# A change to a kernel

A Trainium2 kernel in Tile. Each change is traced through the code before it is run; then its result is given, and at the end why.

## The inputs

From the reference program:

~~~python
kernel_name = 'mk_perceiver_d2_seqx_r2_9d626f'
~~~

The reference program's inputs, by name, type and shape:

~~~text
x: float32 [8, 64, 512]
ctx_1024: float32 [8, 1601, 512]
mask_BxS2_bk0: bool [8, 1601]
L0_xattn_wq: float32 [512, 512]
L0_xattn_bq: float32 [512]
L0_xattn_wk: float32 [512, 512]
L0_xattn_bk: float32 [512]
L0_xattn_wv: float32 [512, 512]
L0_xattn_bv: float32 [512]
L0_xattn_wo: float32 [512, 512]
L0_xattn_bo: float32 [512]
L0_attn_Wq: float32 [16, 32, 32]
L0_attn_Wp: float32 [512, 512]
L0_attn_bp: float32 [512]
L0_ffn_gate_w: float32 [64, 512]
L0_ffn_gate_bias: float32 [64]
L0_ffn_Wg: float32 [64, 352, 512]
L0_ffn_Wu: float32 [64, 352, 512]
L0_ffn_Wd: float32 [64, 512, 352]
L0_ffn_Sg: float32 [704, 512]
L0_ffn_Su: float32 [704, 512]
L0_ffn_Sd: float32 [512, 704]
L1_xattn_Wq: float32 [512, 512]
L1_xattn_bq: float32 [512]
L1_xattn_Wkv: float32 [512, 1024]
L1_xattn_bkv: float32 [1024]
L1_xattn_Wo: float32 [512, 512]
L1_xattn_bo: float32 [512]
L1_attn_Wq: float32 [512, 512]
L1_attn_Wk: float32 [512, 512]
L1_attn_Wv: float32 [512, 512]
L1_attn_Wo: float32 [512, 512]
L1_attn_bo: float32 [512]
L1_ffn_rhs: float32 [512, 512]
~~~

## The kernel

This version passes the check below. Parts that the changes do not touch are left out, as marked.

~~~python
import math
from contextlib import ExitStack
import concourse.bass as bass
import concourse.tile as tile
from concourse import bass_isa, mybir
from concourse.masks import make_identity
from concourse._compat import with_exitstack
F32 = mybir.dt.float32
F32R = mybir.dt.float32r
BF16 = mybir.dt.bfloat16
F16 = mybir.dt.float16
I32 = mybir.dt.int32
U8 = mybir.dt.uint8
AF = mybir.ActivationFunctionType
ALU = mybir.AluOpType
AX = mybir.AxisListType
P = 128
B, S, D = 8, 64, 512
S2 = 1601
KEYS = 1608
H, HD = 16, 32
NT = B * S // P
NC = D // P
E, I = 64, 352
I_CHUNKS = ((0, 128), (128, 128), (256, 96))
NG, GS, TOPK_GROUP, TOPK = 8, 8, 4, 8
MAX_TILES = B * S * TOPK // P + E - 1
TILE_GROUPS = (56, 64, 80, MAX_TILES)
ROUTED_SCALE = 2.5
NEG = -1.0e30
MAGIC = 12582912.0
LN_EPS = 1e-5
INV_SQRT_HD = 1.0 / math.sqrt(HD)
KEY_CHUNKS = tuple((k, 256) for k in range(0, 1280, 256)) + ((1280, KEYS - 1280),)
KEY_TILES = tuple((k, min(P, KEYS - k)) for k in range(0, KEYS, P))
SCORE_CHUNK = KEYS // 4
NKT = len(KEY_TILES)
# ... lines 38 to 40 left out
def perceiver(
    ctx: ExitStack,
    tc: tile.TileContext,
    x,
# ... lines 45 to 67 left out
):
    nc = tc.nc
    const = ctx.enter_context(tc.tile_pool(name="const", bufs=1))
    brow = ctx.enter_context(tc.tile_pool(name="brow", bufs=2))
    small = ctx.enter_context(tc.tile_pool(name="small", bufs=4))
    dram = ctx.enter_context(tc.tile_pool(name="dram", bufs=1, space=bass.MemoryType.DRAM))
    ps = ctx.enter_context(tc.tile_pool(name="ps", bufs=4, space=bass.MemoryType.PSUM))
    ps2 = ctx.enter_context(tc.tile_pool(name="ps2", bufs=2, space=bass.MemoryType.PSUM))
    def bank(name, shape=(P, 512)):
        return ps.tile(list(shape), F32, tag="mm", name=name)
    def two_banks(name):
        return ps2.tile([P, 2, 512], F32, tag="half", name=name)
    turn = [0]
    def evacuate(dst, src):
        turn[0] ^= 1
        if turn[0]:
            nc.vector.tensor_copy(dst, src)
        else:
            nc.scalar.copy(dst, src)
    xs = []
    for t in range(NT):
        xt = const.tile([P, D], F32, tag=f"x{t}", name=f"x{t}")
        nc.sync.dma_start(out=xt, in_=x[t * P : (t + 1) * P, :])
        xs.append(xt)
    biasT = const.tile([P, 4, NC], F32, tag="biasT", name="biasT")
    nc.sync.dma_start(out=biasT, in_=bias_t)
    ident = const.tile([P, P], F32, tag="ident", name="ident")
    make_identity(nc, ident)
    eps = const.tile([P, 1], F32, tag="eps", name="eps")
    nc.gpsimd.memset(eps, LN_EPS)
    causal = const.tile([P, S], F32, tag="causal", name="causal")
    upper = const.tile([P, S], F32, tag="upper", name="upper")
# ... lines 100 to 111 left out
    before = const.tile([P, NG, NG], F32, tag="before", name="before")
# ... lines 113 to 118 left out
        fill=0.0,
# ... lines 120 to 122 left out
    yT = const.tile([P, NC, NT * P], F32, tag="yT", name="yT")
    def attention_pools(stack, layer):
        wp = stack.enter_context(tc.tile_pool(name=f"weights{layer}", bufs=4))
        qp = stack.enter_context(tc.tile_pool(name=f"q{layer}", bufs=1))
        q = qp.tile([P, NC, B, 2, S], F32, tag="qbd", name=f"qbd{layer}")
        nc.gpsimd.memset(q.rearrange("p c b h q -> p (c b h q)"), 0.0)
        return wp, q
    o_dram = dram.tile([MAX_TILES, P, D], F32, name="o_dram")
    n_sure = TILE_GROUPS[0]
    def clear_slots():
        with tc.tile_pool(name="zeros", bufs=1) as zp:
            z = zp.tile([P, D], F32, tag="z", name="z")
            nc.gpsimd.memset(z, 0.0)
            nc.sync.dma_start(
                out=o_dram[n_sure:].rearrange("j p d -> p j d"),
                in_=z.unsqueeze(1).to_broadcast([P, MAX_TILES - n_sure, D]),
            )
    def load_w(src, name):
        t = wpool.tile([P, NC, D], F32, tag="w", name=name)
        nc.sync.dma_start(out=t, in_=src.rearrange("(c p) n -> p c n", p=P))
        return t
    def load_row(i, name):
        t = brow.tile([P, D], F32, tag="brow", name=name)
        nc.sync.dma_start(out=t, in_=bias_r[i : i + 1, :].partition_broadcast(P))
        return t
    def layernorm(name, row_pool=None, both=False):
        mv = small.tile([P, NT, 2], F32, tag="mv", name=f"mv_{name}")
        for t in range(NT):
            st = small.tile([P, nc.vector.BN_STATS_DIM], F32, tag="bnst", name=f"st_{name}{t}")
            nc.vector.bn_stats(st, xs[t])
            nc.vector.bn_aggr(mv[:, t, :], st)
        rstd = small.tile([P, NT], F32, tag="rstd", name=f"rstd_{name}")
        nc.scalar.activation(rstd, mv[:, :, 1], AF.Sqrt, bias=eps, scale=1.0)
        nc.vector.reciprocal(rstd, rstd)
        rows = []
        stack = ExitStack()
        ypool = row_pool or stack.enter_context(tc.tile_pool(name=f"y_{name}", bufs=2))
        for t in range(NT):
            y = ypool.tile(
                [P, D], F32, tag="y", name=f"y_{name}{t}", bufs=NT if row_pool else 2
            )
            nc.vector.tensor_scalar(
                y, xs[t], mv[:, t, 0:1], rstd[:, t : t + 1], ALU.subtract, ALU.mult
            )
            rows.append(y)
            if row_pool is None or both:
                pt = bank(f"yTp_{name}{t}", (P, NC, P))
                for c in range(NC):
                    nc.tensor.transpose(pt[:, c, :], y[:, c * P : (c + 1) * P], ident)
                evacuate(yT[:, :, t * P : (t + 1) * P], pt)
        stack.close()
        return rows
    def put_q(psum, c, bias):
        for i in range(4):
            r = slice(32 * i, 32 * i + 32)
            dst = qbd[r, c, :, i % 2, :]
            src = psum[r, :].rearrange("p (b q) -> p b q", b=B)
            if bias is None:
                evacuate(dst, src)
            elif i % 2:
                nc.vector.tensor_scalar(dst, src, bias[r, c : c + 1], None, ALU.add)
            else:
                nc.scalar.activation(dst, src, AF.Identity, bias=bias[r, c : c + 1], scale=1.0)
    def project_T(w, srcT, c, name):
        p = bank(name)
        for k in range(NC):
            nc.tensor.matmul(
                p,
                lhsT=w[:, k, c * P : (c + 1) * P],
                rhs=srcT[:, k, :],
                start=(k == 0),
                stop=(k == NC - 1),
            )
        return p
    def project(w, srcT, t, name):
        p = bank(name)
        for k in range(NC):
            nc.tensor.matmul(
                p,
                lhsT=srcT[:, k, t * P : (t + 1) * P],
                rhs=w[:, k, :],
                start=(k == 0),
                stop=(k == NC - 1),
            )
        return p
    def add_bias_to_x(row):
        for t in range(NT):
            nc.gpsimd.tensor_tensor(xs[t], xs[t], row, ALU.add)
    def short_attention(pool, kT, vs, scale, masked, w_out, name):
        for t in range(NT):
# ... lines 213 to 227 left out
            pr = pool.tile([P, 16, S], F32, tag="pr", name=f"pr_{name}{t}", bufs=2)
# ... lines 229 to 233 left out
            mx = small.tile([P, 16], F32, tag="mx", name=f"mx_{name}{t}")
# ... lines 235 to 239 left out
            sm = small.tile([P, 16], F32, tag="sm", name=f"sm_{name}{t}")
# ... lines 241 to 243 left out
            prT = pool.tile([P, 2, NC, P], F32, tag="prT", name=f"prT_{name}{t}", bufs=2)
# ... lines 245 to 266 left out
            oT = pool.tile([P, NC, P], F32, tag="oT", name=f"oT_{name}{t}", bufs=2)
# ... lines 268 to 274 left out
    with ExitStack() as stack:
        wpool, qbd = attention_pools(stack, 0)
        pool = stack.enter_context(tc.tile_pool(name="att0", bufs=1))
        w_k = load_w(w0k, "w0k")
        cT = pool.tile([P, NC, B * S], F32, tag="cT", name="cT")
# ... lines 280 to 289 left out
        kT = pool.tile([P, NC, B * S], F32, tag="kT", name="kT0", bufs=2)
# ... lines 291 to 295 left out
        vs = []
        for t in range(NT):
            p = project(w_v, cT, t, f"v0p{t}")
            v = pool.tile([P, D], F32, tag="v", name=f"v0_{t}", bufs=2 * NT)
# ... lines 300 to 307 left out
        w_q = wpool.tile([P, NC, P], F32, tag="bd", name="a0q", bufs=1)
# ... lines 309 to 317 left out
        kT = pool.tile([P, NC, B * S], F32, tag="kT", name="kT1", bufs=2)
# ... lines 319 to 323 left out
        vs = []
        for t in range(NT):
# ... lines 326 to 334 left out
            v = pool.tile([P, D], F32, tag="v", name=f"v1_{t}", bufs=2 * NT)
# ... lines 336 to 339 left out
    with tc.tile_pool(name="moe", bufs=2) as pool, tc.tile_pool(name="route", bufs=2) as rt:
        gate = pool.tile([P, NC, E], F32, tag="gate", name="gate", bufs=1)
        nc.sync.dma_start(out=gate, in_=gate_wT.rearrange("(c p) e -> p c e", p=P))
        gbias = pool.tile([P, E], F32, tag="gbias", name="gbias", bufs=1)
        nc.sync.dma_start(out=gbias, in_=gate_bias.partition_broadcast(P))
        def load_expert(e, name):
            at = bass.ds(e, 1)
            w = pool.tile([P, 2 * NC * I + 2 * D], F32, tag="we", name=f"we{name}", bufs=3)
            nc.sync.dma_start(out=w, in_=we0[at].rearrange("o p n -> (o p) n"))
            w2 = pool.tile([96, D], F32, tag="we2", name=f"we2{name}", bufs=3)
            nc.sync.dma_start(out=w2, in_=we1[at].rearrange("o p n -> (o p) n"))
            g = w[:, 0 : NC * I].rearrange("p (c n) -> p c n", c=NC)
            u = w[:, NC * I : 2 * NC * I].rearrange("p (c n) -> p c n", c=NC)
            d = [w[:, 2 * NC * I : 2 * NC * I + D], w[:, 2 * NC * I + D :], w2]
            return g, u, d
        shared = [load_expert(E + i, f"s{i}") for i in range(2)]
        rows = layernorm("n2", pool, True)
        y_dram = dram.tile([NT * P, D], F32, name="y_dram")
        for t in range(NT):
            nc.sync.dma_start(out=y_dram[t * P : (t + 1) * P, :], in_=rows[t])
        iota_r = pool.tile([P, P], F32, tag="iota_r", name="iota_r", bufs=1)
# ... lines 361 to 363 left out
        token = pool.tile([P, NT], F32, tag="token", name="token", bufs=1)
# ... lines 365 to 367 left out
        ones = pool.tile([P, P], F32, tag="ones", name="ones", bufs=1)
        nc.gpsimd.memset(ones, 1.0)
        earlier = pool.tile([P, P], F32, tag="earlier", name="earlier", bufs=1)
# ... lines 371 to 381 left out
        for t in range(NT):
# ... lines 383 to 391 left out
            scores = rt.tile([P, E], F32, tag="scores", name=f"scores{t}")
            nc.scalar.activation(scores, pl[:, 0:E], AF.Sigmoid)
            choice = rt.tile([P, NG, GS], F32, tag="choice", name=f"choice{t}")
            choice_f = choice.rearrange("p g j -> p (g j)")
            nc.vector.tensor_tensor(choice_f, scores, gbias, ALU.add)
            top = rt.tile([P, NG, 8], F32, tag="top", name=f"top{t}")
            for g in range(NG):
                nc.vector.max(top[:, g, :], choice[:, g, :])
            gsum = rt.tile([P, NG], F32, tag="gsum", name=f"gsum{t}")
# ... lines 401 to 403 left out
            better = rt.tile([P, NG, NG], F32, tag="better", name=f"better{t}")
            equal = rt.tile([P, NG, NG], F32, tag="equal", name=f"equal{t}")
# ... lines 406 to 409 left out
            gmask = rt.tile([P, NG], F32, tag="gmask", name=f"gmask{t}")
# ... lines 411 to 416 left out
            best = rt.tile([P, 8], F32, tag="best", name=f"best{t}")
            nc.vector.max(best, choice_f)
            rest = rt.tile([P, E], F32, tag="rest", name=f"rest{t}")
# ... lines 420 to 422 left out
            sel = pool.tile([P, E], F32, tag="sel", name=f"sel{t}", bufs=NT)
            nc.vector.tensor_tensor(sel, rest, choice_f, ALU.not_equal)
            rw = pool.tile([P, E], F32, tag="rw", name=f"rw{t}", bufs=NT)
            nc.vector.tensor_tensor(rw, sel, scores, ALU.mult)
            den = rt.tile([P, 1], F32, tag="den", name=f"den{t}")
# ... lines 428 to 438 left out
        begun = rt.tile([E, NT], F32, tag="begun", name="begun")
# ... lines 440 to 443 left out
        n_tiles = rt.tile([E, 1], F32, tag="n_tiles", name="n_tiles")
# ... lines 445 to 450 left out
        upto = rt.tile([E, 1], F32, tag="upto", name="upto")
        nc.vector.tensor_copy(upto, pe[0:E, 0:1])
        passed = pool.tile([E, MAX_TILES + 1], F32, tag="passed", name="passed", bufs=1)
# ... lines 454 to 461 left out
        meta = pool.tile([1, MAX_TILES + 1], I32, tag="meta", name="meta", bufs=1)
# ... lines 463 to 468 left out
        lead = rt.tile([E, P], F32, tag="lead", name="lead")
# ... lines 470 to 474 left out
        base = pool.tile([P, E], F32, tag="base", name="base", bufs=1)
        nc.vector.tensor_scalar(base, pb[:, 0:E], float(P), 1.0, ALU.mult, ALU.add)
        slot = pool.tile([P, NT, TOPK], I32, tag="slot", name="slot", bufs=1)
        share = pool.tile([P, NT, TOPK], F32, tag="share", name="share", bufs=1)
        ptab = bank("ptab")
        for t in range(NT):
# ... lines 481 to 489 left out
            key = rt.tile([P, E], F32, tag="key", name=f"key{t}")
            nc.vector.tensor_tensor(key, pp[:, 0:E], base, ALU.add)
            nc.vector.tensor_tensor(key, key, chosen[t], ALU.mult)
            s8 = rt.tile([P, TOPK], F32, tag="s8", name=f"s8_{t}")
            nc.vector.max(s8, key)
            match = pool.tile([P, TOPK, E], F32, tag="match", name=f"match{t}")
# ... lines 496 to 506 left out
            jr = rt.tile([P, 2, TOPK], I32, tag="jr", name=f"jr{t}")
            nc.vector.tensor_scalar(jr[:, 0, :], slot[:, t, :], 7, None, ALU.logical_shift_right)
            nc.vector.tensor_scalar(jr[:, 1, :], slot[:, t, :], P - 1, None, ALU.bitwise_and)
            jrf = rt.tile([P, 2, TOPK], F32, tag="jrf", name=f"jrf{t}")
            nc.vector.tensor_copy(jrf, jr)
            in_row = pool.tile([P, TOPK, P], F16, tag="in_row", name=f"in_row{t}")
# ... lines 513 to 518 left out
            in_tile = pool.tile([P, TOPK, MAX_TILES], F16, tag="in_tile", name=f"in_tile{t}")
# ... lines 520 to 534 left out
        table = pool.tile([P, MAX_TILES], I32, tag="table", name="table", bufs=1)
        nc.vector.tensor_copy(table, ptab[:, 0:MAX_TILES])
        acc = [two_banks(f"acc{i}") for i in range(2)]
        def up_shared(i, hT):
            wg, wu, _ = shared[i]
            for ic, (i0, n) in enumerate(I_CHUNKS):
# ... lines 541 to 551 left out
                sg = pool.tile([P, NT * P], F32, tag="sgs", name=f"sgs{i}_{ic}")
                nc.scalar.activation(sg[0:n, :], pg[0:n, :], AF.Silu)
                nc.vector.tensor_tensor(hT[0:n, ic, :], pu[0:n, :], sg[0:n, :], ALU.mult)
        def down_shared(i, hT):
            for t in range(NT):
                for ic, (_, n) in enumerate(I_CHUNKS):
                    nc.tensor.matmul(
                        acc[t // 2][:, t % 2, :],
                        lhsT=hT[0:n, ic, t * P : (t + 1) * P],
                        rhs=shared[i][2][ic][0:n, :],
                        start=(i == 0 and ic == 0),
                        stop=(i == 1 and ic == 2),
                    )
        hTs = []
        for i in range(2):
            hTs.append(pool.tile([P, 3, NT * P], F32, tag="hTs", name=f"hTs{i}"))
# ... lines 568 to 575 left out
        def fetch(j):
            e = nc.sync.value_load(meta[0:1, j : j + 1], min_val=0, max_val=E - 1)
            loaded[j] = load_expert(e, f"_{j}")
            xg = pool.tile([P, D], F32, tag="xg", name=f"xg{j}", bufs=4)
            nc.gpsimd.indirect_dma_start(
                out=xg,
                out_offset=None,
                in_=y_dram,
                in_offset=bass.IndirectOffsetOnAxis(ap=table[:, j : j + 1], axis=0),
            )
            xgs[j] = xg
        xTs = {}
        hs = {}
        def turn_x(j):
            pt = bank(f"xTp{j}", (P, NC, P))
            for c in range(NC):
                nc.tensor.transpose(pt[:, c, :], xgs[j][:, c * P : (c + 1) * P], ident)
            xTs[j] = pool.tile([P, NC, P], F32, tag="xT", name=f"xT{j}")
            nc.vector.tensor_copy(xTs[j], pt)
            del xgs[j]
        def up(j):
# ... lines 597 to 607 left out
            sg = pool.tile([P, I], F32, tag="sg", name=f"sg{j}")
            nc.scalar.activation(sg, gu[:, 0, 0:I], AF.Silu)
            h = pool.tile([P, I], F32, tag="h", name=f"h{j}")
# ... lines 611 to 613 left out
        def turn_h(j):
            pt = bank(f"hTp{j}", (P, 3, P))
            for ic, (i0, n) in enumerate(I_CHUNKS):
                nc.tensor.transpose(pt[0:n, ic, :], hs[j][:, i0 : i0 + n], ident)
            hT = pool.tile([P, 3, P], F32, tag="hT", name=f"hT{j}")
            nc.scalar.copy(hT[:, 0:2, :], pt[:, 0:2, :])
            nc.scalar.copy(hT[0:96, 2, :], pt[0:96, 2, :])
            hs[j] = hT
        def down(j):
# ... lines 623 to 631 left out
            o = pool.tile([P, D], F32, tag="o", name=f"o{j}", bufs=3)
            evacuate(o, po)
            nc.sync.dma_start(out=o_dram[j], in_=o)
            del hs[j], loaded[j]
        def tiles(j0, j1, ready):
            n = ready
            turn_x(j0)
# ... lines 639 to 653 left out
        with tc.manual_schedule(engines=in_order):
            fetch(0)
            tiles(0, TILE_GROUPS[0], 1)
        for j0, j1 in zip(TILE_GROUPS, TILE_GROUPS[1:]):
            with tc.If(count > j0), tc.manual_schedule(engines=in_order):
                fetch(j0)
                tiles(j0, j1, 1)
        for t in range(NT):
            for k in range(TOPK):
                og = pool.tile([P, D], F32, tag="og", name=f"og{t}_{k}", bufs=4)
                nc.gpsimd.indirect_dma_start(
                    out=og,
                    out_offset=None,
                    in_=o_dram.rearrange("j p d -> (j p) d"),
                    in_offset=bass.IndirectOffsetOnAxis(ap=slot[:, t, k : k + 1], axis=0),
                )
                nc.vector.scalar_tensor_tensor(
                    xs[t], og, share[:, t, k : k + 1], xs[t], ALU.mult, ALU.add
                )
    k_dram = dram.tile([B, NC, P, KEYS], F32, name="k_dram")
    v_dram = dram.tile([B, KEYS, D], F32, name="v_dram")
    with ExitStack() as stack:
        kv = stack.enter_context(tc.tile_pool(name="kv", bufs=2))
        pool = stack.enter_context(tc.tile_pool(name="att1", bufs=2))
        def split(dst_hi, dst_lo, src, low_engine):
            nc.scalar.copy(dst_hi, src)
            low_engine.tensor_tensor(dst_lo, src, dst_hi, ALU.subtract)
        w_parts = []
        for i in range(2):
            parts = [kv.tile([P, NC, D], F32R, tag=f"w{i}{h}", name=f"w1kv{i}{h}", bufs=1) for h in "hl"]
            for k in range(NC):
                raw = kv.tile([P, NC, 256], F32, tag="ctx", name=f"w1kv{i}_{k}", bufs=1)
                raw = raw.rearrange("p c n -> p (c n)")[:, 0:D]
                nc.sync.dma_start(out=raw, in_=w1kv[k * P : (k + 1) * P, i * D : (i + 1) * D])
                split(parts[0][:, k, :], parts[1][:, k, :], raw, nc.vector)
            w_parts.append(parts)
        (wk_hi, wk_lo), (wv_hi, wv_lo) = w_parts
        def project_chunk(b, i):
            k0, n = KEY_CHUNKS[i]
            raw, hi, lo = (
                kv.tile([P, NC, n], t, tag=f"ctx{g}", name=f"ctx{g}{b}_{i}", bufs=1 if g == "" else 2)
                for g, t in (("", F32), ("h", F32R), ("l", F32R))
            )
            nc.sync.dma_start(
                out=raw, in_=ctxT[b, :, k0 : k0 + n].rearrange("(c p) k -> p c k", p=P)
            )
            split(hi, lo, raw, nc.gpsimd)
            kst = kv.tile([P, NC, n], F32, tag="kst", name=f"kst{b}_{i}", bufs=1)
            for c in range(NC):
                p = bank(f"k{b}_{i}_{c}")
                cs = slice(c * P, c * P + P)
                for k in range(NC):
                    for m, (w, x_) in enumerate(((wk_hi, hi), (wk_hi, lo), (wk_lo, hi))):
                        nc.tensor.matmul(
                            p[:, 0:n],
                            lhsT=w[:, k, cs],
                            rhs=x_[:, k, :],
                            start=(k == 0 and m == 0),
                            stop=(k == NC - 1 and m == 2),
                        )
                nc.scalar.activation(
                    kst[:, c, :], p[:, 0:n], AF.Identity, bias=biasT[:, BT_BK1, c : c + 1], scale=1.0
                )
            nc.sync.dma_start(
                out=k_dram[b, :, :, k0 : k0 + n].rearrange("c p k -> p c k"), in_=kst
            )
            nt = (n + P - 1) // P
            vst = kv.tile([P, nt, D], F32, tag="vst", name=f"vst{b}_{i}", bufs=1)
            for j in range(nt):
                o = j * P
                rows = min(P, n - o)
                p = bank(f"v{b}_{i}_{j}")
                for k in range(NC):
                    for m, (x_, w) in enumerate(((hi, wv_hi), (hi, wv_lo), (lo, wv_hi))):
                        nc.tensor.matmul(
                            p[0:rows, :],
                            lhsT=x_[:, k, o : o + rows],
                            rhs=w[:, k, :],
                            start=(k == 0 and m == 0),
                            stop=(k == NC - 1 and m == 2),
                        )
                evacuate(vst[0:rows, j, :], p[0:rows, :])
            full = n // P
            nc.sync.dma_start(
                out=v_dram[b, k0 : k0 + full * P, :].rearrange("(j p) n -> p j n", p=P),
                in_=vst[:, 0:full, :],
            )
            if full < nt:
                nc.sync.dma_start(
                    out=v_dram[b, k0 + full * P : k0 + n, :], in_=vst[0 : n - full * P, full, :]
                )
        fold = pool.tile([P, 64], F32, tag="fold", name="fold", bufs=1)
        nc.vector.tensor_tensor(fold, ident[:, 0:64], ident[:, 64:P], ALU.add)
        q_hi, q_lo = [], []
        for i in range(2):
            h = pool.tile([P, 8, 2, S], F32R, tag=f"q_hi{i}", name=f"q_hi{i}", bufs=1)
            nc.gpsimd.memset(h.rearrange("p a h q -> p (a h q)").bitcast(F32), 0.0)
            l = pool.tile([P, NC, 2, S], F32R, tag=f"q_lo{i}", name=f"q_lo{i}", bufs=1)
            nc.gpsimd.memset(l.rearrange("p a h q -> p (a h q)").bitcast(F32), 0.0)
            q_hi.append(h)
            q_lo.append(l)
        qT = pool.tile([P, NC, B, S], F32, tag="qT", name="qT", bufs=1)
        bv = load_row(BR_BV1, "bv1")
        masks = {}
        units = {}
        def split_queries(b):
            h, l = q_hi[b % 2], q_lo[b % 2]
            for i in range(4):
                par, hh = i // 2, i % 2
                r = slice(32 * i, 32 * i + 32)
                o = (32 * i + 64) % P
                by_pair = h.rearrange("p (c t) h q -> p c t h q", t=2)[:, :, par, hh, :]
                src = qT[r, :, b, :]
                nc.vector.tensor_copy(by_pair[r], src)
                nc.vector.tensor_copy(by_pair[o : o + 32], src)
                nc.vector.tensor_tensor(l[r, :, hh, :], src, by_pair[r], ALU.subtract)
            m8 = pool.tile([P, KEYS], U8, tag="m8", name=f"m8_{b}", bufs=1)
            nc.sync.dma_start(out=m8, in_=mask[b : b + 1, :].partition_broadcast(P))
            mb = pool.tile([P, KEYS], BF16, tag="mb", name=f"mb_{b}")
            nc.gpsimd.tensor_scalar(mb, m8, NEG, 0.0, ALU.mult, ALU.add)
            masks[b] = mb
        def load_unit(b, c):
            kr = pool.tile([P, KEYS], F32, tag="kr", name=f"kr{b}_{c}", bufs=1)
            nc.sync.dma_start(out=kr, in_=k_dram[b, c])
            ks = []
            for par in range(2):
                k = pool.tile([P, KEYS], F32R, tag="ks", name=f"ks{b}_{c}_{par}", bufs=3)
                own = slice(64 * par, 64 * par + 64)
                other = slice(64 - 64 * par, P - 64 * par)
                nc.scalar.copy(k[own], kr[own])
                nc.vector.tensor_tensor(k[other], kr[own], k[own], ALU.subtract)
                ks.append(k)
            vr = pool.tile([P, NKT, 2, 64], F32, tag="vr", name=f"vr{b}_{c}", bufs=1)
            last = KEYS - (NKT - 1) * P
            cs = slice(c * P, c * P + P)
            nc.sync.dma_start(
                out=vr[:, 0 : NKT - 1].rearrange("p j a d -> p j (a d)"),
                in_=v_dram[b, 0 : (NKT - 1) * P, cs].rearrange("(j p) d -> p j d", p=P),
            )
            nc.sync.dma_start(
                out=vr[0:last, NKT - 1].rearrange("p a d -> p (a d)"),
                in_=v_dram[b, (NKT - 1) * P :, cs],
            )
            vs = []
            for par in range(2):
                v = pool.tile([P, NKT, 2, 64], F32R, tag="vs", name=f"vs{b}_{c}_{par}", bufs=3)
                for r, j in (
                    (slice(0, P), slice(0, NKT - 1)),
                    (slice(0, last), slice(NKT - 1, NKT)),
                ):
                    split(v[r, j, 0, :], v[r, j, 1, :], vr[r, j, par], nc.vector)
                vs.append(v)
            units[b, c] = ks, vs
        def scores_of(b, pair):
            c, par = pair // 2, pair % 2
            own = slice(64 * par, 64 * par + 64)
            k = units[b, c][0][par]
            s = pool.tile([P, KEYS], F32, tag="s", name=f"s{b}_{pair}")
            mx = small.tile([P, 2], F32, tag="mx2", name=f"mx{b}_{pair}")
            for half in range(2):
                sc = two_banks(f"sc{b}_{pair}_{half}")
                h0 = 2 * half * SCORE_CHUNK
                for q in range(2):
                    at = slice(h0 + q * SCORE_CHUNK, h0 + (q + 1) * SCORE_CHUNK)
                    nc.tensor.matmul(
                        sc[:, q, 0:SCORE_CHUNK],
                        lhsT=q_hi[b % 2][:, pair].rearrange("p h q -> p (h q)"),
                        rhs=k[:, at],
                        start=True,
                        stop=False,
                    )
                    nc.tensor.matmul(
                        sc[:, q, 0:SCORE_CHUNK],
                        lhsT=q_lo[b % 2][own, c].rearrange("p h q -> p (h q)"),
                        rhs=k[own, at],
                        start=False,
                        stop=True,
                    )
                at = slice(h0, h0 + 2 * SCORE_CHUNK)
                nc.vector.tensor_tensor_reduce(
                    out=s[:, at].rearrange("p (a k) -> p a k", a=2),
                    in0=sc[:, :, 0:SCORE_CHUNK],
                    in1=masks[b][:, at].rearrange("p (a k) -> p a k", a=2),
                    scale=1.0,
                    scalar=-3.0e38,
                    op0=ALU.add,
                    op1=ALU.max,
                    accum_out=mx[:, half : half + 1],
                )
            nmx = small.tile([P, 1], F32, tag="nmx", name=f"nmx{b}_{pair}")
            nc.vector.tensor_scalar(nmx, mx[:, 0:1], mx[:, 1:2], -INV_SQRT_HD, ALU.max, ALU.mult)
            den = small.tile([P, 1], F32, tag="den2", name=f"den{b}_{pair}")
            nc.scalar.activation(s, s, AF.Exp, bias=nmx, scale=INV_SQRT_HD, accum_out=den)
            nc.vector.reciprocal(den, den)
            return b, pair, s, den
        def attend(b, pair, s, den):
            c, par = pair // 2, pair % 2
            vs = units[b, c][1][par]
            po = bank(f"po{b}_{pair}")
            for j0 in range(0, NKT, 4):
                group = list(enumerate(KEY_TILES))[j0 : j0 + 4]
                pt = bank(f"sTp{b}_{pair}_{j0}", (P, 4, P))
                for j, (k0, n) in group:
                    nc.tensor.transpose(pt[0:n, j - j0, :], s[:, k0 : k0 + n], ident)
                n, m = group[-1][1][1], len(group)
                sT = pool.tile([P, 4, 2, P], F32R, tag="sT", name=f"sT{b}_{pair}_{j0}", bufs=3)
                split(sT[0:n, 0:m, 0, :], sT[0:n, 0:m, 1, :], pt[0:n, 0:m, :], nc.vector)
                for j, (_, n) in group:
                    nc.tensor.matmul(
                        po[:, 0 : 2 * P],
                        lhsT=vs[0:n, j].rearrange("p a d -> p (a d)"),
                        rhs=sT[0:n, j - j0].rearrange("p a q -> p (a q)"),
                        start=(j == 0),
                        stop=(j == NKT - 1),
                    )
            lo = pool.tile([P, P], F32, tag="o_lo", name=f"o_lo{b}_{pair}")
            nc.scalar.copy(lo, po[:, P : 2 * P])
            ot = pool.tile([P, P], F32, tag="o", name=f"o{b}_{pair}")
            nc.vector.tensor_tensor(ot, po[:, 0:P], lo, ALU.add)
            pq = bank(f"pq{b}_{pair}")
            nc.tensor.matmul(pq[:, 0:64], lhsT=ot, rhs=fold, start=True, stop=True)
            for hh in range(2):
                r = slice(S * hh, S * hh + S)
                d0 = 64 * pair + HD * hh
                nc.vector.scalar_tensor_tensor(
                    heads[b][r, pair, :],
                    pq[r, HD * hh : HD * hh + HD],
                    den[r, :],
                    bv[r, d0 : d0 + HD],
                    ALU.mult,
                    ALU.add,
                )
        def merge_heads(b):
            if b % 2 == 0:
                oTs[b // 2] = pool.tile([P, 2, 2, P], F32, tag="oT1", name=f"oT1_{b}")
            oT = oTs[b // 2]
            pt = bank(f"oTp{b}", (P, 2, P))
            for g in range(2):
                nc.tensor.transpose(
                    pt[:, g, :],
                    heads[b][:, 4 * g : 4 * g + 4, :].rearrange("p a d -> p (a d)"),
                    ident,
                )
            q0 = (b % 2) * S
            for g in range(2):
                evacuate(
                    oT[:, g, :, q0 : q0 + S], pt[:, g, :].rearrange("p (h q) -> p h q", h=2)
                )
            if b % 2:
                t = b // 2
                pp = project(wo1, oT.rearrange("p g h q -> p (g h) q"), 0, f"pp1_{t}")
                nc.vector.tensor_tensor(xs[t], pp, xs[t], ALU.add)
        heads = {}
        oTs = {}
        chunks = [(b, i) for b in range(B) for i in range(len(KEY_CHUNKS))]
        n_chunks = len(KEY_CHUNKS)
        done = 0
        def project_to(n):
            nonlocal done
            while done < min(n, len(chunks)):
                project_chunk(*chunks[done])
                done += 1
        project_to(n_chunks)
        layernorm("n3")
        with tc.tile_pool(name="wq1", bufs=1) as qpool:
            for half in range(2):
                w_q = qpool.tile([P, NC, 2 * P], F32, tag="wq", name=f"w1q{half}")
                cs = slice(half * 2 * P, (half + 1) * 2 * P)
                nc.sync.dma_start(out=w_q, in_=w1q[:, cs].rearrange("(c p) n -> p c n", p=P))
                for c in range(2):
                    nc.scalar.activation(
                        qT[:, 2 * half + c].rearrange("p b q -> p (b q)"),
                        project_T(w_q, yT, c, f"q2p{half}{c}"),
                        AF.Identity,
                        bias=biasT[:, BT_BQ1, 2 * half + c : 2 * half + c + 1],
                        scale=1.0,
                    )
        bo = load_row(BR_BO1, "bo1")
# ... lines 932 to 934 left out
        pending = None
        for b in range(B):
            heads[b] = pool.tile([P, 8, HD], F32, tag="heads", name=f"heads{b}")
            split_queries(b)
            load_unit(b, 0)
            for pair in range(8):
                if pair % 2 == 1 and pair < 7:
                    load_unit(b, pair // 2 + 1)
                ready = scores_of(b, pair)
                if pending is not None:
                    attend(*pending)
                    if pair == 0:
                        merge_heads(b - 1)
                pending = ready
                project_to(n_chunks * (b + 1) + (pair + 1) * n_chunks // 8)
        attend(*pending)
        merge_heads(B - 1)
    wpool, qbd = attention_pools(ctx, 1)
    with tc.tile_pool(name="att2", bufs=1) as pool:
        w_q = load_w(a1q, "a1q")
# ... lines 955 to 960 left out
        kT = pool.tile([P, NC, B * S], F32, tag="kT", name="kT3")
        for c in range(NC):
            put_q(project_T(w_q, yT, c, f"q3p{c}"), c, None)
        for c in range(NC):
            evacuate(kT[:, c, :], project_T(w_k, yT, c, f"k3p{c}"))
        vs = []
        for t in range(NT):
            v = pool.tile([P, D], F32, tag="v", name=f"v3_{t}", bufs=NT)
            evacuate(v, project(w_v, yT, t, f"v3p{t}"))
            vs.append(v)
        add_bias_to_x(bo)
        amax = pool.tile([P, D], F32, tag="amax", name="amax")
        nc.vector.tensor_reduce(
            amax, w_f.rearrange("p c n -> p n c"), AX.X, ALU.max, apply_absolute_value=True
        )
        w_scale = pool.tile([P, D], F32, tag="w_scale", name="w_scale")
        nc.gpsimd.partition_all_reduce(w_scale, amax, P, bass_isa.ReduceOp.max)
        nc.vector.tensor_scalar(w_scale, w_scale, 1e-12, 1.0 / 127.0, ALU.max, ALU.mult)
        nc.vector.reciprocal(amax, w_scale)
        w_int = pool.tile([P, NC, D], BF16, tag="w_int", name="w_int")
        nc.vector.tensor_tensor(w_f, w_f, amax.unsqueeze(1).to_broadcast([P, NC, D]), ALU.mult)
        nc.vector.tensor_scalar(w_f, w_f, 127.0, -127.0, ALU.min, ALU.max)
        nc.vector.tensor_scalar(w_int, w_f, MAGIC, MAGIC, ALU.add, ALU.subtract)
        short_attention(pool, kT, vs, INV_SQRT_HD, True, w_o, "a1")
        rows = layernorm("n5", pool)
        for t, y in enumerate(rows):
            scale = small.tile([P, 1], F32, tag="yscale", name=f"yscale{t}")
            nc.vector.tensor_reduce(scale, y, AX.X, ALU.max, apply_absolute_value=True)
            nc.vector.tensor_scalar(scale, scale, 1e-12, 1.0 / 127.0, ALU.max, ALU.mult)
            inv = small.tile([P, 1], F32, tag="yinv", name=f"yinv{t}")
            nc.vector.reciprocal(inv, scale)
            nc.vector.tensor_scalar(y, y, inv, 127.0, ALU.mult, ALU.min)
            nc.vector.tensor_scalar(y, y, -127.0, MAGIC, ALU.max, ALU.add)
# ... lines 994 to 997 left out
            qT = pool.tile([P, NC, P], BF16, tag="qT", name=f"qT{t}", bufs=2)
# ... lines 999 to 1032 left out
    def up(w, shared):
        w = np.concatenate([w, shared.reshape(2, I, D)])
        return f(w.transpose(0, 2, 1).reshape(E + 2, NC, P, I).transpose(0, 2, 1, 3))
# ... lines 1036 to 1056 left out
def kernel(**inputs):
# ... lines 1058 to 1062 left out
    for name, a in _laid_out(inputs).items():
        arrays[f"in_{name}"] = a
        dt = mybir.dt.from_np(a.dtype)
        args.append(nc.dram_tensor(f"in_{name}", a.shape, dt, kind="ExternalInput").ap())
    out = nc.dram_tensor("out_0", (B * S, D), F32, kind="ExternalOutput").ap()
# ... lines 1068 to 1072 left out
~~~

## The check

Each version is built for the chip and then run in the instruction-level simulator with its race detector on. The run must end, and the outputs must be finite and agree with the reference within bounds. A version can fail by a data race, a semaphore race, a deadlock, NaN or inf, wrong values, a read of memory that it has not written, or a refusal by the build. The simulator fills memory that was never written with NaN and refuses most reads of bytes that still belong to an earlier tile. Tile gives a tile its slot at its first write; tiles of one tag take their slots in the order in which the code first writes them, while other ready work may be reordered; a deadlock over slots is found when the kernel is built.

## Change 1, to the kernel above

~~~diff
--- before.py
+++ after.py
@@ -34,6 +34,8 @@
 KEY_CHUNKS = tuple((k, 256) for k in range(0, 1280, 256)) + ((1280, KEYS - 1280),)
 KEY_TILES = tuple((k, min(P, KEYS - k)) for k in range(0, KEYS, P))
 SCORE_CHUNK = KEYS // 4
+EARLY = 1
+FILLED = 50
 NKT = len(KEY_TILES)
 BT_BQ0, BT_BK0, BT_BQ1, BT_BK1 = range(4)
 BR_BV0, BR_BO0, BR_BP0, BR_BV1, BR_BO1, BR_BO2 = range(6)
@@ -688,16 +690,20 @@
                 split(parts[0][:, k, :], parts[1][:, k, :], raw, nc.vector)
             w_parts.append(parts)
         (wk_hi, wk_lo), (wv_hi, wv_lo) = w_parts
+        staged = {}
+        def stage_chunk(b, i):
+            k0, n = KEY_CHUNKS[i]
+            raw = kv.tile([P, NC, n], F32, tag="ctx", name=f"ctx{b}_{i}", bufs=1)
+            nc.sync.dma_start(
+                out=raw, in_=ctxT[b, :, k0 : k0 + n].rearrange("(c p) k -> p c k", p=P)
+            )
+            hi = kv.tile([P, NC, n], F32R, tag="ctxh", name=f"ctxh{b}_{i}")
+            lo = kv.tile([P, NC, n], F32R, tag="ctxl", name=f"ctxl{b}_{i}")
+            split(hi, lo, raw, nc.gpsimd)
+            staged[b, i] = hi, lo
         def project_chunk(b, i):
             k0, n = KEY_CHUNKS[i]
-            raw, hi, lo = (
-                kv.tile([P, NC, n], t, tag=f"ctx{g}", name=f"ctx{g}{b}_{i}", bufs=1 if g == "" else 2)
-                for g, t in (("", F32), ("h", F32R), ("l", F32R))
-            )
-            nc.sync.dma_start(
-                out=raw, in_=ctxT[b, :, k0 : k0 + n].rearrange("(c p) k -> p c k", p=P)
-            )
-            split(hi, lo, raw, nc.gpsimd)
+            hi, lo = staged.pop((b, i))
             kst = kv.tile([P, NC, n], F32, tag="kst", name=f"kst{b}_{i}", bufs=1)
             for c in range(NC):
                 p = bank(f"k{b}_{i}_{c}")
@@ -714,6 +720,7 @@
                 nc.scalar.activation(
                     kst[:, c, :], p[:, 0:n], AF.Identity, bias=biasT[:, BT_BK1, c : c + 1], scale=1.0
                 )
+                yield
             nc.sync.dma_start(
                 out=k_dram[b, :, :, k0 : k0 + n].rearrange("c p k -> p c k"), in_=kst
             )
@@ -732,7 +739,11 @@
                             start=(k == 0 and m == 0),
                             stop=(k == NC - 1 and m == 2),
                         )
-                evacuate(vst[0:rows, j, :], p[0:rows, :])
+                    if k == 1:
+                        yield
+                nc.vector.tensor_copy(vst[0:rows, j, :], p[0:rows, :])
+                if j < nt - 1:
+                    yield
             full = n // P
             nc.sync.dma_start(
                 out=v_dram[b, k0 : k0 + full * P, :].rearrange("(j p) n -> p j n", p=P),
@@ -742,6 +753,15 @@
                 nc.sync.dma_start(
                     out=v_dram[b, k0 + full * P : k0 + n, :], in_=vst[0 : n - full * P, full, :]
                 )
+            yield
+        def project_all():
+            order = [(b, i) for b in range(B) for i in range(len(KEY_CHUNKS))]
+            stage_chunk(*order[0])
+            for n, at in enumerate(order):
+                for piece, _ in enumerate(project_chunk(*at)):
+                    if piece == 1 and n + 1 < len(order):
+                        stage_chunk(*order[n + 1])
+                    yield
         fold = pool.tile([P, 64], F32, tag="fold", name="fold", bufs=1)
         nc.vector.tensor_tensor(fold, ident[:, 0:64], ident[:, 64:P], ALU.add)
         q_hi, q_lo = [], []
@@ -772,17 +792,10 @@
             mb = pool.tile([P, KEYS], BF16, tag="mb", name=f"mb_{b}")
             nc.gpsimd.tensor_scalar(mb, m8, NEG, 0.0, ALU.mult, ALU.add)
             masks[b] = mb
+        raws = {}
         def load_unit(b, c):
             kr = pool.tile([P, KEYS], F32, tag="kr", name=f"kr{b}_{c}", bufs=1)
             nc.sync.dma_start(out=kr, in_=k_dram[b, c])
-            ks = []
-            for par in range(2):
-                k = pool.tile([P, KEYS], F32R, tag="ks", name=f"ks{b}_{c}_{par}", bufs=3)
-                own = slice(64 * par, 64 * par + 64)
-                other = slice(64 - 64 * par, P - 64 * par)
-                nc.scalar.copy(k[own], kr[own])
-                nc.vector.tensor_tensor(k[other], kr[own], k[own], ALU.subtract)
-                ks.append(k)
             vr = pool.tile([P, NKT, 2, 64], F32, tag="vr", name=f"vr{b}_{c}", bufs=1)
             last = KEYS - (NKT - 1) * P
             cs = slice(c * P, c * P + P)
@@ -794,84 +807,100 @@
                 out=vr[0:last, NKT - 1].rearrange("p a d -> p (a d)"),
                 in_=v_dram[b, (NKT - 1) * P :, cs],
             )
-            vs = []
-            for par in range(2):
-                v = pool.tile([P, NKT, 2, 64], F32R, tag="vs", name=f"vs{b}_{c}_{par}", bufs=3)
-                for r, j in (
-                    (slice(0, P), slice(0, NKT - 1)),
-                    (slice(0, last), slice(NKT - 1, NKT)),
-                ):
-                    split(v[r, j, 0, :], v[r, j, 1, :], vr[r, j, par], nc.vector)
-                vs.append(v)
-            units[b, c] = ks, vs
-        def scores_of(b, pair):
+            raws[b, c] = kr, vr
+        def split_pair(b, pair):
+            c, par = pair // 2, pair % 2
+            kr, vr = raws[b, c]
+            last = KEYS - (NKT - 1) * P
+            k = pool.tile([P, KEYS], F32R, tag="ks", name=f"ks{b}_{pair}", bufs=3)
+            own = slice(64 * par, 64 * par + 64)
+            other = slice(64 - 64 * par, P - 64 * par)
+            nc.scalar.copy(k[own], kr[own])
+            nc.vector.tensor_tensor(k[other], kr[own], k[own], ALU.subtract)
+            v = pool.tile([P, NKT, 2, 64], F32R, tag="vs", name=f"vs{b}_{pair}", bufs=3)
+            for r, j in ((slice(0, P), slice(0, NKT - 1)), (slice(0, last), slice(NKT - 1, NKT))):
+                split(v[r, j, 0, :], v[r, j, 1, :], vr[r, j, par], nc.gpsimd)
+            units[b, pair] = k, v
+        def score(b, pair, half):
             c, par = pair // 2, pair % 2
             own = slice(64 * par, 64 * par + 64)
-            k = units[b, c][0][par]
-            s = pool.tile([P, KEYS], F32, tag="s", name=f"s{b}_{pair}")
-            mx = small.tile([P, 2], F32, tag="mx2", name=f"mx{b}_{pair}")
-            for half in range(2):
-                sc = two_banks(f"sc{b}_{pair}_{half}")
-                h0 = 2 * half * SCORE_CHUNK
-                for q in range(2):
-                    at = slice(h0 + q * SCORE_CHUNK, h0 + (q + 1) * SCORE_CHUNK)
-                    nc.tensor.matmul(
-                        sc[:, q, 0:SCORE_CHUNK],
-                        lhsT=q_hi[b % 2][:, pair].rearrange("p h q -> p (h q)"),
-                        rhs=k[:, at],
-                        start=True,
-                        stop=False,
-                    )
-                    nc.tensor.matmul(
-                        sc[:, q, 0:SCORE_CHUNK],
-                        lhsT=q_lo[b % 2][own, c].rearrange("p h q -> p (h q)"),
-                        rhs=k[own, at],
-                        start=False,
-                        stop=True,
-                    )
-                at = slice(h0, h0 + 2 * SCORE_CHUNK)
-                nc.vector.tensor_tensor_reduce(
-                    out=s[:, at].rearrange("p (a k) -> p a k", a=2),
-                    in0=sc[:, :, 0:SCORE_CHUNK],
-                    in1=masks[b][:, at].rearrange("p (a k) -> p a k", a=2),
-                    scale=1.0,
-                    scalar=-3.0e38,
-                    op0=ALU.add,
-                    op1=ALU.max,
-                    accum_out=mx[:, half : half + 1],
-                )
+            k = units[b, pair][0]
+            if half == 0:
+                probs[b, pair] = (
+                    pool.tile([P, KEYS], F32, tag="s", name=f"s{b}_{pair}"),
+                    small.tile([P, 2], F32, tag="mx2", name=f"mx{b}_{pair}"),
+                )
+            s, mx = probs[b, pair]
+            sc = two_banks(f"sc{b}_{pair}_{half}")
+            h0 = 2 * half * SCORE_CHUNK
+            for q in range(2):
+                at = slice(h0 + q * SCORE_CHUNK, h0 + (q + 1) * SCORE_CHUNK)
+                nc.tensor.matmul(
+                    sc[:, q, 0:SCORE_CHUNK],
+                    lhsT=q_hi[b % 2][:, pair].rearrange("p h q -> p (h q)"),
+                    rhs=k[:, at],
+                    start=True,
+                    stop=False,
+                )
+                nc.tensor.matmul(
+                    sc[:, q, 0:SCORE_CHUNK],
+                    lhsT=q_lo[b % 2][own, c].rearrange("p h q -> p (h q)"),
+                    rhs=k[own, at],
+                    start=False,
+                    stop=True,
+                )
+            at = slice(h0, h0 + 2 * SCORE_CHUNK)
+            nc.vector.tensor_tensor_reduce(
+                out=s[:, at].rearrange("p (a k) -> p a k", a=2),
+                in0=sc[:, :, 0:SCORE_CHUNK],
+                in1=masks[b][:, at].rearrange("p (a k) -> p a k", a=2),
+                scale=1.0,
+                scalar=-3.0e38,
+                op0=ALU.add,
+                op1=ALU.max,
+                accum_out=mx[:, half : half + 1],
+            )
+        def exponentiate(b, pair):
+            s, mx = probs[b, pair]
             nmx = small.tile([P, 1], F32, tag="nmx", name=f"nmx{b}_{pair}")
             nc.vector.tensor_scalar(nmx, mx[:, 0:1], mx[:, 1:2], -INV_SQRT_HD, ALU.max, ALU.mult)
             den = small.tile([P, 1], F32, tag="den2", name=f"den{b}_{pair}")
             nc.scalar.activation(s, s, AF.Exp, bias=nmx, scale=INV_SQRT_HD, accum_out=den)
+            probs[b, pair] = s, den
+        groups = [list(enumerate(KEY_TILES))[j0 : j0 + 4] for j0 in range(0, NKT, 4)]
+        def turn_s(b, pair, g):
+            group = groups[g]
+            s = probs[b, pair][0]
+            pt = bank(f"sTp{b}_{pair}_{g}", (P, 4, P))
+            for j, (k0, n) in group:
+                nc.tensor.transpose(pt[0:n, j % 4, :], s[:, k0 : k0 + n], ident)
+            n, m = group[-1][1][1], len(group)
+            sT = pool.tile([P, 4, 2, P], F32R, tag="sT", name=f"sT{b}_{pair}_{g}", bufs=3)
+            split(sT[0:n, 0:m, 0, :], sT[0:n, 0:m, 1, :], pt[0:n, 0:m, :], nc.vector)
+            turned[b, pair, g] = sT
+        def weigh(b, pair, g):
+            sT = turned.pop((b, pair, g))
+            if g == 0:
+                sums[b, pair] = bank(f"po{b}_{pair}")
+            for j, (_, n) in groups[g]:
+                nc.tensor.matmul(
+                    sums[b, pair][:, 0 : 2 * P],
+                    lhsT=units[b, pair][1][0:n, j].rearrange("p a d -> p (a d)"),
+                    rhs=sT[0:n, j % 4].rearrange("p a q -> p (a q)"),
+                    start=(j == 0),
+                    stop=(j == NKT - 1),
+                )
+        def add_parts(b, pair):
+            ot = pool.tile([P, 2, P], F32, tag="o", name=f"o{b}_{pair}")
+            nc.scalar.copy(ot.rearrange("p a q -> p (a q)"), sums[b, pair][:, 0 : 2 * P])
+            sums[b, pair] = sums[b, pair], ot
+        def put_heads(b, pair):
+            po, ot = sums.pop((b, pair))
+            den = probs.pop((b, pair))[1]
+            pq = po[:, 2 * P : 2 * P + 64]
+            for i in range(2):
+                nc.tensor.matmul(pq, lhsT=ot[:, i], rhs=fold, start=(i == 0), stop=(i == 1))
             nc.vector.reciprocal(den, den)
-            return b, pair, s, den
-        def attend(b, pair, s, den):
-            c, par = pair // 2, pair % 2
-            vs = units[b, c][1][par]
-            po = bank(f"po{b}_{pair}")
-            for j0 in range(0, NKT, 4):
-                group = list(enumerate(KEY_TILES))[j0 : j0 + 4]
-                pt = bank(f"sTp{b}_{pair}_{j0}", (P, 4, P))
-                for j, (k0, n) in group:
-                    nc.tensor.transpose(pt[0:n, j - j0, :], s[:, k0 : k0 + n], ident)
-                n, m = group[-1][1][1], len(group)
-                sT = pool.tile([P, 4, 2, P], F32R, tag="sT", name=f"sT{b}_{pair}_{j0}", bufs=3)
-                split(sT[0:n, 0:m, 0, :], sT[0:n, 0:m, 1, :], pt[0:n, 0:m, :], nc.vector)
-                for j, (_, n) in group:
-                    nc.tensor.matmul(
-                        po[:, 0 : 2 * P],
-                        lhsT=vs[0:n, j].rearrange("p a d -> p (a d)"),
-                        rhs=sT[0:n, j - j0].rearrange("p a q -> p (a q)"),
-                        start=(j == 0),
-                        stop=(j == NKT - 1),
-                    )
-            lo = pool.tile([P, P], F32, tag="o_lo", name=f"o_lo{b}_{pair}")
-            nc.scalar.copy(lo, po[:, P : 2 * P])
-            ot = pool.tile([P, P], F32, tag="o", name=f"o{b}_{pair}")
-            nc.vector.tensor_tensor(ot, po[:, 0:P], lo, ALU.add)
-            pq = bank(f"pq{b}_{pair}")
-            nc.tensor.matmul(pq[:, 0:64], lhsT=ot, rhs=fold, start=True, stop=True)
             for hh in range(2):
                 r = slice(S * hh, S * hh + S)
                 d0 = 64 * pair + HD * hh
@@ -883,6 +912,7 @@
                     ALU.mult,
                     ALU.add,
                 )
+            del units[b, pair]
         def merge_heads(b):
             if b % 2 == 0:
                 oTs[b // 2] = pool.tile([P, 2, 2, P], F32, tag="oT1", name=f"oT1_{b}")
@@ -905,15 +935,16 @@
                 nc.vector.tensor_tensor(xs[t], pp, xs[t], ALU.add)
         heads = {}
         oTs = {}
-        chunks = [(b, i) for b in range(B) for i in range(len(KEY_CHUNKS))]
-        n_chunks = len(KEY_CHUNKS)
+        pieces = project_all()
+        per_batch = sum(NC + 2 * ((n + P - 1) // P) for _, n in KEY_CHUNKS)
         done = 0
-        def project_to(n):
+        def fill(n):
             nonlocal done
-            while done < min(n, len(chunks)):
-                project_chunk(*chunks[done])
+            for _ in range(n):
+                if next(pieces, pieces) is pieces:
+                    return
                 done += 1
-        project_to(n_chunks)
+        fill(EARLY * per_batch)
         layernorm("n3")
         with tc.tile_pool(name="wq1", bufs=1) as qpool:
             for half in range(2):
@@ -932,23 +963,59 @@
         add_bias_to_x(bo)
         wo1 = yT
         nc.sync.dma_start(out=wo1, in_=w1o.rearrange("(c p) n -> p c n", p=P))
-        pending = None
-        for b in range(B):
-            heads[b] = pool.tile([P, 8, HD], F32, tag="heads", name=f"heads{b}")
-            split_queries(b)
-            load_unit(b, 0)
-            for pair in range(8):
-                if pair % 2 == 1 and pair < 7:
-                    load_unit(b, pair // 2 + 1)
-                ready = scores_of(b, pair)
-                if pending is not None:
-                    attend(*pending)
-                    if pair == 0:
-                        merge_heads(b - 1)
-                pending = ready
-                project_to(n_chunks * (b + 1) + (pair + 1) * n_chunks // 8)
-        attend(*pending)
-        merge_heads(B - 1)
+        probs, turned, sums = {}, {}, {}
+        slots = [(b, pair) for b in range(B) for pair in range(8)]
+        total = B * per_batch
+        def ahead(n):
+            if n < len(slots):
+                b, pair = slots[n]
+                if pair == 0:
+                    split_queries(b)
+                if pair % 2 == 0:
+                    load_unit(b, pair // 2)
+        ahead(0)
+        split_pair(*slots[0])
+        ahead(1)
+        split_pair(*slots[1])
+        ahead(2)
+        for half in range(2):
+            score(*slots[0], half)
+        exponentiate(*slots[0])
+        for n, now in enumerate(slots):
+            b, pair = now
+            if pair == 0:
+                heads[b] = pool.tile([P, 8, HD], F32, tag="heads", name=f"heads{b}")
+            goal = min(total, EARLY * per_batch + (n + 1) * (total - EARLY * per_batch) // FILLED)
+            n_fill = goal - done
+            def part(i):
+                fill(n_fill * (i + 1) // 6 - n_fill * i // 6)
+            after = slots[n + 1] if n + 1 < len(slots) else None
+            if after:
+                score(*after, 0)
+            part(0)
+            if after:
+                score(*after, 1)
+                exponentiate(*after)
+            turn_s(*now, 0)
+            part(1)
+            turn_s(*now, 1)
+            weigh(*now, 0)
+            if n + 2 < len(slots):
+                split_pair(*slots[n + 2])
+            ahead(n + 3)
+            part(2)
+            turn_s(*now, 2)
+            turn_s(*now, 3)
+            weigh(*now, 1)
+            part(3)
+            weigh(*now, 2)
+            weigh(*now, 3)
+            add_parts(*now)
+            part(4)
+            put_heads(*now)
+            if pair == 7:
+                merge_heads(b)
+            part(5)
     wpool, qbd = attention_pools(ctx, 1)
     with tc.tile_pool(name="att2", bufs=1) as pool:
         w_q = load_w(a1q, "a1q")
~~~

### Trace

1. Hunks in order.
 - Constants `EARLY = 1`, `FILLED = 50`.
 - `stage_chunk`: tags ctx, ctxh, ctxl move out of `project_chunk`.
 - `project_chunk` becomes a generator, with yields after each key column, inside each value row tile and at the end. Value evacuation moves to VectorE.
 - `project_all`: stages chunk n+1 during chunk n.
 - `load_unit` keeps only the DMAs into kr and vr. `split_pair` fills ks and vs per pair, with the low part of v on GpSimd.
 - `score`, `exponentiate`, `turn_s`, `weigh`, `add_parts`, `put_heads` replace `scores_of` and `attend`. o grows to [P, 2, P], o_lo goes, and pq moves into columns 256 to 319 of po's bank.
 - `fill` replaces `project_to`. The main loop is a pipeline with `ahead`, reading k_dram and v_dram earlier.

2. Staging. `stage_chunk(*order[0])` runs before the first piece, then `piece == 1` stages the next chunk. At chunk 0, slot 0 of ctxh/ctxl is in use and chunk 1 takes slot 1; chunk 2 is staged during chunk 1, when chunk 0's matmuls are all already written. Two slots suffice. `staged.pop((b, i))` runs at the first `next` of that chunk, after its staging. raw has one slot, released by `split`, which directly follows the load. This closes.

3. Does the piece count match `per_batch`? A chunk yields 4 for keys, nt at `k == 1`, nt-1 between row tiles, and 1 at the end: 4 + 2nt. Five chunks with nt = 2 give 8 each; the last, n = 328 and nt = 3, gives 10. `per_batch = sum(NC + 2 * ...)` is 40 + 10 = 50, so the totals agree: total = 400. The last yield follows the v_dram store, so a batch is entirely stored once its 50th piece is done.

4. Ring slots. At n, `split_pair(n+2)` needs the ks and vs slots of pair n-1, whose last readers (`score(n-1, 1)` for ks, `weigh(n-1, 3)` for vs) were written by the end of trip n-1. Pairs n, n+1, n+2 fill three slots. kr and vr have one slot: at n = 1, `split_pair` of pair 3 precedes `ahead(4)`, which loads unit 2. At the start pairs 0 and 1 are split before `ahead(2)`. s has two slots: pair n and pair n+1. q_hi and q_lo alternate by b, and `split_queries(b)` at n = 8b-3 overwrites batch b-2, already scored. mb has two slots on the same pattern. No cycle appears.

5. PSUM. Does the `mm` tag with four slots stall? A projection may pause holding one bank at `k == 1`; po holds another; the two transposes in a part take the rest, and each is evacuated by its own `split`. The next user always follows evacuations already written. No deadlock is found there. `pq = po[:, 2 * P : 2 * P + 64]` starts with `start=(i == 0)`. The Trainium skill's PSUM page states that a first matmul clears the written bits of the whole bank on the 32-partition quadrants it writes, but leaves the data. The two pq matmuls then accumulate as one group; columns 256 to 319 lie within 512. This closes.

6. Engines. `split(..., nc.gpsimd)` for v reads vr and v in SBUF, with no PSUM operand. `nc.vector.tensor_copy(vst...)` reads PSUM, which VectorE may. The sum over `ot[:, 0]` and `ot[:, 1]` through fold equals fold of (hi + lo), the former value. `den` gets its reciprocal before use in `put_heads`. Space: o doubles while o_lo goes, so the pool total does not grow from them.

7. Who writes k_dram[b] and v_dram[b] before `load_unit(b, 0)`? In the passing code `project_to(n_chunks * (b + 1) + (pair + 1) * n_chunks // 8)` had, at pair 7 of batch b, finished all of batch b+1 before that batch's `load_unit`. Now `ahead(n + 3)` loads unit 0 of batch b when n + 3 = 8b.
 - Before the loop, `fill(EARLY * per_batch)` gives done = 50, batch 0 only. Units 0 and 1 loaded by `ahead(0)` and `ahead(2)` are covered.
 - The goal at n is 50 + (n+1) * 350 // 50 = 50 + 7(n+1).
 - n = 0: goal 57. n = 4: goal 85.
 - n = 5: n_fill = 92 - 85 = 7. `part(0)` fills 7 // 6 = 1. `part(1)` fills 14 // 6 - 1 = 1. done = 87. Then `split_pair(*slots[7])`, then `ahead(8)`: slots[8] is (1, 0), so `split_queries(1)` and `load_unit(1, 0)`.
 - Batch 1 needs done = 100, but done is 87.

8. What is missing at 87? Batch 1 has 37 pieces: chunks 0 to 3 take 32, leaving 5 of chunk 4. Resuming after the fourth key yield issues chunk 4's k_dram store, so keys 0 to 1279 are stored; chunk 5, keys 1280 to 1607, has not been projected at all. For v_dram, rows 1024 to 1607 of batch 1 are unwritten, since chunk 4's value store comes after its remaining pieces. Yet `nc.sync.dma_start(out=kr, in_=k_dram[b, c])` reads all 1608 columns, and the vr loads read rows 0 to 1607.

9. Could Tile order the read after the later stores? Dependencies are tracked from accesses in written order; the stores of chunk 5 are written after this load and so become write-after-read, behind it. No store to batch 1's chunk 5 exists earlier, and k_dram is a tile with no initial fill. The read therefore finds never-written DRAM on every schedule.

10. Other batches. b = 2, n = 13: done = 50 + 91 + 2 = 143, need 150: short. b = 3, n = 21: 50 + 147 + 2 = 199, need 200: short by one, the final value store. b = 4, n = 29: 253 + 2, need 250: enough. Batches 5 and 6 gain further, and batch 7 has exactly the 400 it needs. The fault hits batches 1 to 3.

11. Consequence. The first event is the load of kr for (1, 0) from unwritten bytes of k_dram. If the simulator only carries its NaN fill along, the NaN would then reach the scores of pair 8, and the symptom could be named NaN instead. No earlier fault stands: slots, banks and operands close in steps 2 to 6. The forecast is a failure by reading memory never written, with NaN as the lesser alternative.

Verdict before the run: it reads memory that it has not written, or goes out of bounds (chance of passing: 3 in 100).

### Result

The version produced NaN or inf.

~~~text
NonfiniteError: v_dram_6631 has 9216 nan elements, 100%
~~~

## Trying a fix

Steps 7 and 8 found it: v_dram, 9216 elements, is 72 rows (1536 to 1607) by 128 columns, the second vr load, wholly unstored. The message names no batch. The load must find its batch stored; `EARLY = 2` supplies that for batches 1 to 3 and retains the later filling.

~~~diff
--- before.py
+++ after.py
@@ -35,5 +35,5 @@
 KEY_TILES = tuple((k, min(P, KEYS - k)) for k in range(0, KEYS, P))
 SCORE_CHUNK = KEYS // 4
-EARLY = 1
+EARLY = 2
 FILLED = 50
 NKT = len(KEY_TILES)
~~~

Before the loop 100 pieces are done, then six per trip. At the end of trip n - 1, with n = 8b - 3, done is 130, 178, 226, 274, 322, 370 and 400 for b = 1 to 7, against needs of 100, 150, 200, 250, 300, 350 and 400. No tile grows, so space is unchanged. The remaining risk is a race that the NaN hid, or a slot fault in the new order; the rings in steps 2, 4 and 5 make that unlikely. Chance of passing: 90 in 100.

The patched version passed the check.

The run confirms that 100 early pieces close the fault; it was not run on a chip. It cures the fault at the count: no line moves, but more stores are traced before each of the loads at fault. As a result 50 more pieces precede `layernorm("n3")`, and the trips fill 300 instead of 350, six each instead of seven. Batches 4 to 7 were already covered, and no other place needs mending.

## Why change 1 failed

The rule that decides the case is that a store has to be traced before the load that reads its bytes, since a dependency follows the order in which the running code issues the accesses, not the order of the source lines. It comes from the code and from the way accesses are tracked. Before the change `project_to` protected these lines by finishing the next batch within the current one. A chip would meet the same fault (not run): it would read whatever DRAM held.

The trace in hindsight. The cause was reached, in steps 7 to 9, and the counts in steps 3, 7, 8 and 10 hold on recount. Step 10's "the final value store" names too little: the one piece missing for batch 3 issues both value stores of chunk 5, rows 1280 to 1535 and rows 1536 to 1607.

Step 11 is false where it ranks reading memory never written first, "with NaN as the lesser alternative": NaN is what was reported. Its "The first event is the load of kr" is not what the message shows: kr is first in written order, but the report names the tail of `v_dram`. Why the partly unwritten k read was not reported is not shown.

Step 5 counts the holders of the four `mm` banks (a paused projection, po and two transposes) but leaves out the banks of `merge_heads`. A deadlock over slots is found at the build, which the first version got through before its NaN was reported, and the patched version passed the whole check. No second fault showed.

To carry over. When a producer becomes a generator paced by a fill count, compute the pieces done at each consumer load, including partial trips, and compare with the pieces whose stores that load reads; a read traced before its store is not held for it.
